# A change to a kernel

A Trainium2 kernel in raw Bass. Each change is traced through the code before it is run; then its result is given, and at the end why.

## The kernel

This version passes the check below.

~~~python
from contextlib import ExitStack
import numpy as np
import concourse.bass as bass
from concourse import mybir
BATCH, FEATS, DIM = 2048, 26, 128
HID1, HID2 = 512, 256
ONEHOT = [4, 6, 7, 9, 10, 15, 17, 19]
VECS = FEATS + 1
PAIRS = VECS * (VECS - 1) // 2
KT = 3
KP = PAIRS // KT
TILES = 16
P = 128
def build(nc, dense_t, ids, ids_t, tables, weights, y):
    fp32, fp32r, fp16, i32 = (mybir.dt.float32, mybir.dt.float32r, mybir.dt.float16, mybir.dt.int32)
    ALU, ACT = mybir.AluOpType, mybir.ActivationFunctionType
    TD, TQ = 2, 4
    DUOS, QUADS = TILES // TD, TILES // TQ
    DS, QS = TD * P, TQ * P
    RP = 125
    GATHERED = [f for f in reversed(range(FEATS)) if f not in ONEHOT]
    NH, NG = len(ONEHOT), len(GATHERED)
    CH = [tables[f].shape[0] // RP for f in ONEHOT]
    CH_AT = [sum(CH[:n]) for n in range(NH)]
    CH_MAX = max(CH)
    assert all(tables[f].shape[0] == RP * c for f, c in zip(ONEHOT, CH)) and NG % 2 == 0
    PER = 4
    PACKS = PER * NH
    PW = CH_MAX // PER
    assert all(c == CH_MAX for c in CH)
    RING = 6
    RAWS, HIGHS = 3, 2
    PARTS = 2
    FG = 2
    GROUPS = NG // FG
    ROWS_RING = 6
    M1, M2 = HID1 // P, HID2 // P
    GC = VECS - 1
    HALF = 16
    BL = 32
    PAD = BL - GC
    W1 = TD
    W2 = W1 + M1
    W3 = W2 + M2
    NW = W3 + 1
    ROWS_IN_A = 15
    ROWS_AFTER = {}
    for j in range(ROWS_IN_A):
        ROWS_AFTER.setdefault(max(j, 31 - 5 * (ROWS_IN_A - 1 - j) // 2), []).append(j)
    ROWS_AFTER_GRAM = {0: [15], 1: [16, 17]}
    TURN_AFTER = {RING - 1: [0, 1, 2], RING + 1: [3]}
    PAIRS_AFTER_GRAM = {2: 0, 3: 1}
    LAYER1_AFTER = {1: (0, 0), 3: (0, 1), 5: (0, 2), 7: (0, 3), 17: (1, 0), 19: (1, 1), 21: (1, 2), 23: (1, 3)}
    LAYER2_AFTER = {9: (0, 0), 11: (0, 1), 25: (1, 0), 27: (1, 1)}
    LAYER3_AFTER = {13: 0, 29: 1}
    PAIRS_AFTER = {14: 2, 15: 3}
    VEC_USES = 2 * GROUPS + 2 * TQ
    def rows_at(q, j):
        return VEC_USES * q + {15: 17, 16: 20, 17: 21}.get(j, j)
    def gram_at(q, t, h):
        return VEC_USES * q + {0: 15, 1: 18, 2: 22, 3: 24}[t] + h
    def place(v):
        return VECS - 1 - v
    def pairs_of(c, n):
        end = PAD + PAIRS - c * (c + 1) // 2
        return slice(end - 1, end - 1 - n if end > n else None, -1)
    ids_v = ids.rearrange("(p t) f -> p t f", t=TILES)
    ctx = ExitStack()
    with ctx:
        def sb(name, shape, dt=fp32):
            return ctx.enter_context(nc.sbuf_tensor(name, shape, dt))
        def bank(name):
            return ctx.enter_context(nc.psum_tensor(name, [P, 512], fp32))
        def sem(name):
            return ctx.enter_context(nc.semaphore(name))
        ids_all = sb("ids_all", [P, TILES, FEATS], i32)
        rows = sb("rows", [P, ROWS_RING, FG, TD, DIM])
        xT = sb("xT", [P, 2, QS])
        vecT = sb("vecT", [P, QS, VECS])
        parts = sb("parts", [RP, PARTS, sum(CH), DIM], fp32r)
        onehot = sb("onehot", [RP, RING, PW, QS], fp32r)
        idsT = sb("idsT", [NH, BATCH], fp16)
        ids_i = vecT[0:NH, :, :].rearrange("n s v -> n (s v)")[:, 0:BATCH].bitcast(i32)
        y_cols = sb("y_cols", [P, TILES])
        pick = sb("pick", [NH, NH, P], fp16)
        row_f = sb("row_f", [RP, CH_MAX])
        row_i = sb("row_i", [RP, CH_MAX], i32)
        ident = sb("ident", [P, P])
        late_len = max(2 * (PAD + PAIRS) + KT * DS + 3 * BL * GC + (M1 + M2) * DS, (RAWS + HIGHS) * CH_MAX * DIM)
        late = sb("late", [P, late_len])
        tables_at = [late[0:RP, n * CH_MAX * DIM:(n + 1) * CH_MAX * DIM] for n in range(RAWS + HIGHS)]
        raw, high = tables_at[:RAWS], tables_at[RAWS:]
        at = 0
        def late_view(n):
            nonlocal at
            at += n
            return late[:, at - n:at]
        pairs = late_view(2 * (PAD + PAIRS)).rearrange("p (t m) -> p t m", t=2)
        pairsT = late_view(KT * DS).rearrange("p (k s) -> p k s", k=KT)
        dots = late_view(2 * BL * GC).rearrange("p (t i c) -> p t i c", t=2, c=GC)
        turned = late_view(GC * BL).rearrange("p (c i) -> p c i", c=GC)
        h1 = late_view(M1 * DS).rearrange("p (m s) -> p m s", m=M1)
        h2 = late_view(M2 * DS).rearrange("p (m s) -> p m s", m=M2)
        w_all = sb("w_all", [P, weights.shape[1] - HID1])
        w1x = w_all[:, 0:HID1]
        w1x2 = h1[:, 0:HID1 // DS, :].rearrange("p m s -> p (m s)")
        w1p = w_all[0:KP, HID1:(1 + KT) * HID1].rearrange("p (k n) -> p k n", k=KT)
        w2_at = (1 + KT) * HID1
        w2_sb = w_all[:, w2_at:w2_at + M1 * HID2].rearrange("p (k n) -> p k n", k=M1)
        small = w2_at + M1 * HID2
        w3_sb = w_all[:, small:small + M2]
        b1_sb = w_all[:, small + M2:small + M2 + M1]
        b2_sb = w_all[:, small + M2 + M1:small + 2 * M2 + M1]
        vec_bank = [bank(f"vec_bank{n}") for n in range(2)]
        work_bank = [bank(f"work_bank{n}") for n in range(2)]
        sum_bank = [bank(f"sum_bank{n}") for n in range(2)]
        id_bank = [bank(f"id_bank{n}") for n in range(2)]
        ids_loaded = sem("ids_loaded")
        ids_t_loaded = sem("ids_t_loaded")
        raw_loaded = [sem(f"raw_loaded{n}") for n in range(RAWS)]
        x_loaded = [sem(f"x_loaded{n}") for n in range(2)]
        weights_loaded, w1x2_loaded = sem("weights_loaded"), sem("w1x2_loaded")
        gathered = [sem(f"gathered{n}") for n in range(ROWS_RING)]
        ones_set, ident_set, pick_set = sem("ones_set"), sem("ident_set"), sem("pick_set")
        rows_numbered, row_f_set = sem("rows_numbered"), sem("row_f_set")
        ids_cast = sem("ids_cast")
        masked, high_set, low_set = sem("masked"), sem("high_set"), sem("low_set")
        w1x_summed = sem("w1x_summed")
        vec_filled, vec_drained = sem("vec_filled"), sem("vec_drained")
        work_filled, work_drained = sem("work_filled"), sem("work_drained")
        sum_drained = sem("sum_drained")
        id_filled = sem("id_filled")
        x_copied = sem("x_copied")
        tile_turned, pairs_set = sem("tile_turned"), sem("pairs_set")
        pack_set, pack_done = sem("pack_set"), sem("pack_done")
        y_stored = sem("y_stored")
        block = ctx.enter_context(nc.Block())
        @block.sync
        def _(sp):
            sp.dma_start(ids_all[:], ids_v).then_inc(ids_loaded, 16)
            sp.dma_start(ids_i, ids_t).then_inc(ids_t_loaded, 16)
            def load_raw(n):
                if n >= RAWS:
                    sp.wait_ge(low_set, n - RAWS + 1)
                src = tables[ONEHOT[n]].rearrange("(p c) d -> p (c d)", c=CH[n])
                dst = raw[n % RAWS][:, 0:CH[n] * DIM]
                sp.dma_start(dst[0:120, :], src[0:120, :]).then_inc(raw_loaded[n % RAWS], 16)
                sp.dma_start(dst[120:RP, :], src[120:RP, :]).then_inc(raw_loaded[n % RAWS], 16)
            def load_x(q):
                if q >= 2:
                    sp.wait_ge(work_filled, NW * (2 * (q - 2) + 1) + W2)
                sp.dma_start(xT[:, q % 2, :], dense_t[:, q * QS:(q + 1) * QS]).then_inc(x_loaded[q % 2], 16)
            for n in range(RAWS):
                load_raw(n)
            load_x(0)
            for n in range(RAWS, NH):
                load_raw(n)
            sp.dma_start(w_all[:], weights[:, HID1:]).then_inc(weights_loaded, 16)
            sp.wait_ge(low_set, NH)
            sp.wait_ge(high_set, NH)
            sp.dma_start(w1x2, weights[:, 0:HID1]).then_inc(w1x2_loaded, 16)
            for q in range(1, QUADS):
                load_x(q)
            sp.wait_ge(work_drained, NW * DUOS)
            sp.dma_start(y.rearrange("(p t) o -> p (t o)", t=TILES), y_cols[:]).then_inc(y_stored, 16)
            sp.wait_ge(y_stored, 16)
        @block.gpsimd
        def _(pool):
            nc.gpsimd.memset(ident[:], 0.0).then_inc(ones_set, 1)
            nc.gpsimd.memset(pick[:], 0.0).then_inc(ones_set, 1)
            nc.gpsimd.iota(row_i[:], pattern=[[1, CH_MAX]], base=0, channel_multiplier=CH_MAX
                           ).then_inc(rows_numbered, 1)
            pool.wait_ge(ones_set, 2)
            nc.gpsimd.affine_select(out=ident[:], in_=ident[:], compare_op=ALU.not_equal, fill=1.0, base=0,
                                    pattern=[[-1, P]], channel_multiplier=1).then_inc(ident_set, 1)
            nc.gpsimd.affine_select(out=pick[:], in_=pick[:], compare_op=ALU.not_equal, fill=1.0, base=0,
                                    pattern=[[-1, NH], [0, P]], channel_multiplier=1).then_inc(pick_set, 1)
            pool.wait_ge(ids_loaded, 16)
            for g in range(DUOS * GROUPS):
                d, j = g // GROUPS, g % GROUPS
                if g >= ROWS_RING:
                    freed = g - ROWS_RING
                    pool.wait_ge(vec_filled, rows_at(freed // (2 * GROUPS), freed % (2 * GROUPS)) + 1)
                for n in range(FG):
                    f = GATHERED[FG * j + n]
                    for t in range(TD):
                        nc.gpsimd.indirect_dma_start(
                            rows[:, g % ROWS_RING, n, t, :], None, tables[f],
                            bass.IndirectOffsetOnAxis(ids_all[:, TD * d + t, f:f + 1], 0)
                        ).then_inc(gathered[g % ROWS_RING], 16)
        @block.vector
        def _(dve):
            dve.wait_ge(rows_numbered, 1)
            nc.vector.tensor_copy(row_f[:], row_i[:]).then_inc(row_f_set, 1)
            def split_table(n):
                size = CH[n] * DIM
                whole, top = raw[n % RAWS][:, 0:size], high[n % HIGHS][:, 0:size]
                dve.wait_ge(raw_loaded[n % RAWS], 32 * (n // RAWS + 1))
                if n >= HIGHS:
                    dve.wait_ge(high_set, n - HIGHS + 1)
                    dve.wait_ge(low_set, n - HIGHS + 1)
                nc.vector.tensor_scalar(top.bitcast(i32), whole.bitcast(i32), -4096, None, ALU.bitwise_and
                                        ).then_inc(masked, 1)
                dve.wait_ge(masked, n + 1)
                low = parts[:, 1, CH_AT[n]:CH_AT[n] + CH[n], :].rearrange("p c d -> p (c d)")
                nc.vector.tensor_tensor(low, whole, top, ALU.subtract).then_inc(low_set, 1)
            def set_pack(q, p):
                n, c0 = p // PER, (p % PER) * PW
                use = PACKS * q + p
                if p % PER == 0:
                    dve.wait_ge(id_filled, NH * q + n + 1)
                if use >= RING:
                    dve.wait_ge(pack_done, use - RING + 1)
                numbers = row_f[:, c0:c0 + PW]
                got = id_bank[(NH * q + n) % 2][0:RP, :]
                nc.vector.tensor_tensor(
                    onehot[:, use % RING, :, :],
                    bass.AP(got.tensor, got.offset, [got.ap[0], [0, PW], [1, QS]]),
                    bass.AP(numbers.tensor, numbers.offset, [numbers.ap[0], [1, PW], [0, QS]]),
                    ALU.is_equal).then_inc(pack_set, 1)
            def turn(q, t):
                tile = TQ * q + t
                dve.wait_ge(vec_drained, gram_at(q, t, 1) + 1)
                if tile:
                    dve.wait_ge(pairs_set, tile)
                nc.vector.transpose(turned.rearrange("p c i -> p (c i)"),
                                    dots[:, tile % 2, :, :].rearrange("p i c -> p c i")).then_inc(tile_turned, 1)
                if tile >= 2:
                    dve.wait_ge(work_filled, NW * ((tile - 2) // TD) + (tile - 2) % TD + 1)
                dve.wait_ge(tile_turned, tile + 1)
                for c in range(GC):
                    last = nc.vector.tensor_copy(pairs[:, tile % 2, pairs_of(c, c + 1)], turned[:, c, 0:c + 1])
                last.then_inc(pairs_set, 1)
            dve.wait_ge(ids_t_loaded, 16)
            nc.vector.tensor_copy(idsT[:], ids_i).then_inc(ids_cast, 1)
            dve.wait_ge(row_f_set, 1)
            dve.wait_ge(ids_cast, 1)
            for n in range(NH):
                split_table(n)
                for p in range(PER * n, PER * (n + 1)):
                    set_pack(0, p)
            dve.wait_ge(weights_loaded, 16)
            dve.wait_ge(w1x2_loaded, 16)
            nc.vector.tensor_tensor(w1x, w1x, w1x2, ALU.add).then_inc(w1x_summed, 1)
            for q in range(1, QUADS):
                for p in range(PACKS):
                    set_pack(q, p)
                    for t in TURN_AFTER.get(p, []):
                        turn(q - 1, t)
            for t in range(TQ):
                turn(QUADS - 1, t)
        @block.scalar
        def _(act):
            def set_high(n):
                act.wait_ge(masked, n + 1)
                nc.scalar.copy(parts[:, 0, CH_AT[n]:CH_AT[n] + CH[n], :].rearrange("p c d -> p (c d)"),
                               high[n % HIGHS][:, 0:CH[n] * DIM]).then_inc(high_set, 1)
            def copy_x(q):
                act.wait_ge(x_loaded[q % 2], 16 * (q // 2 + 1))
                if q:
                    act.wait_ge(vec_filled, gram_at(q - 1, TQ - 1, 1) + 1)
                else:
                    act.wait_ge(ids_cast, 1)
                nc.scalar.copy(vecT[:, :, place(0)], xT[:, q % 2, :]).then_inc(x_copied, 1)
            def drain_sum(q, n):
                use = NH * q + n
                act.wait_ge(pack_done, PER * use + PER)
                nc.scalar.copy(vecT[:, :, place(ONEHOT[n] + 1)], sum_bank[use % 2][:]).then_inc(sum_drained, 1)
            def drain_rows(q, j):
                use, s0 = rows_at(q, j), j // GROUPS * DS
                low, high_place = (place(GATHERED[FG * (j % GROUPS) + n] + 1) for n in range(FG))
                act.wait_ge(vec_filled, use + 1)
                nc.scalar.copy(vecT[:, s0:s0 + DS, low:high_place + 1:high_place - low].rearrange("d s v -> d v s"),
                               vec_bank[use % 2][:].rearrange("d (v s) -> d v s", v=FG)
                               ).then_inc(vec_drained, 1)
            def drain_gram(q, t, h):
                tile, use = TQ * q + t, gram_at(q, t, h)
                if h == 0 and tile >= 2:
                    act.wait_ge(tile_turned, tile - 1)
                act.wait_ge(vec_filled, use + 1)
                nc.scalar.copy(dots[:, tile % 2, h * HALF:(h + 1) * HALF, :],
                               vec_bank[use % 2][:, 0:HALF * GC].rearrange("p (i f) -> p i f", f=GC)
                               ).then_inc(vec_drained, 1)
            def drain_pairs(q, t):
                d, t2 = 2 * q + t // TD, t % TD
                use = NW * d + t2
                act.wait_ge(work_filled, use + 1)
                nc.scalar.copy(pairsT[0:KP, :, t2 * P:(t2 + 1) * P],
                               work_bank[use % 2][0:KP, 0:KT * P].rearrange("m (b s) -> m b s", b=KT)
                               ).then_inc(work_drained, 1)
            def drain_unit(d, at, m, h, b):
                if d == 0 and at == W1 and m == 0:
                    act.wait_ge(weights_loaded, 16)
                use = NW * d + at + m
                act.wait_ge(work_filled, use + 1)
                nc.scalar.activation(h[:, m, :], work_bank[use % 2][:, 0:DS], ACT.Relu,
                                     bias=b[:, m:m + 1]).then_inc(work_drained, 1)
            def drain_y(d):
                use = NW * d + W3
                act.wait_ge(work_filled, use + 1)
                nc.scalar.copy(y_cols[:, TD * d:TD * (d + 1)], work_bank[use % 2][:, 0:TD]).then_inc(work_drained, 1)
            def drain_mlp(q, p):
                if p in PAIRS_AFTER:
                    drain_pairs(q, PAIRS_AFTER[p])
                if p in LAYER1_AFTER:
                    d, m = LAYER1_AFTER[p]
                    drain_unit(2 * q + d, W1, m, h1, b1_sb)
                if p in LAYER2_AFTER:
                    d, m = LAYER2_AFTER[p]
                    drain_unit(2 * q + d, W2, m, h2, b2_sb)
                if p in LAYER3_AFTER:
                    drain_y(2 * q + LAYER3_AFTER[p])
            for n in range(HIGHS):
                set_high(n)
            for q in range(QUADS):
                if q:
                    copy_x(q)
                for p in range(PACKS):
                    if q == 0 and p % PER == 0 and p // PER + HIGHS < NH:
                        set_high(p // PER + HIGHS)
                    if p % PER == PER - 1:
                        drain_sum(q, p // PER)
                    for j in ROWS_AFTER.get(p, []):
                        drain_rows(q, j)
                    if q:
                        drain_mlp(q - 1, p)
                    elif p == 1:
                        copy_x(0)
                for t in range(TQ):
                    for h in range(2):
                        drain_gram(q, t, h)
                    for j in ROWS_AFTER_GRAM.get(t, []):
                        drain_rows(q, j)
                    if t in PAIRS_AFTER_GRAM:
                        drain_pairs(q, PAIRS_AFTER_GRAM[t])
            for p in range(PACKS):
                drain_mlp(QUADS - 1, p)
        @block.tensor
        def _(pe):
            def spread_ids(use):
                q, n = use // NH, use % NH
                if q >= QUADS:
                    return
                if use >= 2:
                    pe.wait_ge(pack_set, PER * (use - 1))
                nc.tensor.matmul(id_bank[use % 2][:], pick[:, n, :],
                                 idsT[:, q * QS:(q + 1) * QS], start=True, stop=True).then_inc(id_filled, 1)
            def lookup(q, p):
                n, c0 = p // PER, (p % PER) * PW
                use, into = PACKS * q + p, NH * q + n
                if q == 0 and p % PER == 0:
                    pe.wait_ge(high_set, n + 1)
                    pe.wait_ge(low_set, n + 1)
                if p % PER == 0 and into >= 2:
                    pe.wait_ge(sum_drained, into - 1)
                pe.wait_ge(pack_set, use + 1)
                for c in range(PW):
                    for part in range(PARTS):
                        last = nc.tensor.matmul(sum_bank[into % 2][:],
                                                parts[:, part, CH_AT[n] + c0 + c, :], onehot[:, use % RING, c, :],
                                                start=(p % PER == 0 and c == 0 and part == 0),
                                                stop=(p % PER == PER - 1 and c == PW - 1 and part == PARTS - 1))
                last.then_inc(pack_done, 1)
            def free_vec(use):
                if use >= 2:
                    pe.wait_ge(vec_drained, use - 1)
            def transpose_rows(q, j):
                use, into = 2 * GROUPS * q + j, rows_at(q, j)
                pe.wait_ge(gathered[use % ROWS_RING], 16 * FG * TD * (use // ROWS_RING + 1))
                free_vec(into)
                for n in range(FG):
                    for t in range(TD):
                        last = nc.tensor.transpose(vec_bank[into % 2][:, (n * TD + t) * P:(n * TD + t + 1) * P],
                                                   rows[:, use % ROWS_RING, n, t, :], ident[:])
                last.then_inc(vec_filled, 1)
            def gram(q, t, h):
                into = gram_at(q, t, h)
                free_vec(into)
                for i in range(HALF):
                    for j in range(4):
                        s = t * P + BL * j + h * HALF + i
                        last = nc.tensor.matmul(vec_bank[into % 2][BL * j:BL * j + GC, i * GC:(i + 1) * GC],
                                                vecT[:, s, 0:GC], vecT[:, s, 1:VECS], start=True, stop=True)
                last.then_inc(vec_filled, 1)
            def free_work(use):
                if use >= 2:
                    pe.wait_ge(work_drained, use - 1)
            def transpose_pairs(q, t):
                d, t2 = 2 * q + t // TD, t % TD
                use = NW * d + t2
                pe.wait_ge(pairs_set, TQ * q + t + 1)
                free_work(use)
                for b in range(KT):
                    last = nc.tensor.transpose(work_bank[use % 2][0:KP, b * P:(b + 1) * P],
                                               pairs[:, t2, PAD + b * KP:PAD + (b + 1) * KP], ident[:])
                last.then_inc(work_filled, 1)
            def layer1(d, m):
                use = NW * d + W1 + m
                free_work(use)
                cols, out = slice(m * P, (m + 1) * P), work_bank[use % 2][:, 0:DS]
                nc.tensor.matmul(out, w1x[:, cols], xT[:, d // 2 % 2, d % 2 * DS:(d % 2 + 1) * DS], start=True, stop=False)
                if m == 0:
                    pe.wait_ge(work_drained, NW * d + W1)
                for b in range(KT):
                    last = nc.tensor.matmul(out, w1p[:, b, cols], pairsT[0:KP, b, :],
                                            start=False, stop=(b == KT - 1))
                last.then_inc(work_filled, 1)
            def layer2(d, m):
                use = NW * d + W2 + m
                free_work(use)
                if m == 0:
                    pe.wait_ge(work_drained, NW * d + W2)
                for b in range(M1):
                    last = nc.tensor.matmul(work_bank[use % 2][:, 0:DS], w2_sb[:, b, m * P:(m + 1) * P],
                                            h1[:, b, :], start=(b == 0), stop=(b == M1 - 1))
                last.then_inc(work_filled, 1)
            def layer3(d):
                use = NW * d + W3
                pe.wait_ge(work_drained, use)
                for t in range(TD):
                    for b in range(M2):
                        last = nc.tensor.matmul(work_bank[use % 2][:, t:t + 1], h2[:, b, t * P:(t + 1) * P],
                                                w3_sb[:, b:b + 1], start=(b == 0), stop=(b == M2 - 1))
                last.then_inc(work_filled, 1)
            def mlp(q, p):
                if p in PAIRS_AFTER:
                    transpose_pairs(q, PAIRS_AFTER[p])
                if p in LAYER1_AFTER:
                    d, m = LAYER1_AFTER[p]
                    layer1(2 * q + d, m)
                if p in LAYER2_AFTER:
                    d, m = LAYER2_AFTER[p]
                    layer2(2 * q + d, m)
                if p in LAYER3_AFTER:
                    layer3(2 * q + LAYER3_AFTER[p])
            pe.wait_ge(pick_set, 1)
            pe.wait_ge(ids_cast, 1)
            spread_ids(0)
            spread_ids(1)
            pe.wait_ge(ident_set, 1)
            for q in range(QUADS):
                if q == 1:
                    pe.wait_ge(w1x_summed, 1)
                for p in range(PACKS):
                    if p % PER == 1:
                        spread_ids(NH * q + p // PER + 2)
                    lookup(q, p)
                    for j in ROWS_AFTER.get(p, []):
                        transpose_rows(q, j)
                    if q:
                        mlp(q - 1, p)
                pe.wait_ge(sum_drained, NH * (q + 1))
                pe.wait_ge(x_copied, q + 1)
                pe.wait_ge(vec_drained, rows_at(q, GROUPS - 1) + 1)
                for t in range(TQ):
                    if t == TD:
                        pe.wait_ge(vec_drained, rows_at(q, 2 * GROUPS - 1) + 1)
                    for h in range(2):
                        gram(q, t, h)
                    for j in ROWS_AFTER_GRAM.get(t, []):
                        transpose_rows(q, j)
                    if t in PAIRS_AFTER_GRAM:
                        transpose_pairs(q, PAIRS_AFTER_GRAM[t])
            for p in range(PACKS):
                mlp(QUADS - 1, p)
def kernel(**inputs):
    import concourse.bacc as bacc
    from concourse.bass_utils import run_bass_kernel_spmd
    nc = bacc.Bacc("TRN2", target_bir_lowering=False, num_devices=1)
    arrays, aps = {}, {}
    def add(name, a):
        a = np.ascontiguousarray(a)
        arrays[f"in_{name}"] = a
        aps[name] = nc.dram_tensor(f"in_{name}", a.shape, mybir.dt.from_np(a.dtype), kind="ExternalInput").ap()
    dense, ids = np.asarray(inputs["r_dense_features"]), np.asarray(inputs["ids"])
    add("dense_t", dense.reshape(P, TILES, DIM).transpose(2, 1, 0).reshape(DIM, BATCH))
    add("ids", ids)
    add("ids_t", ids.reshape(P, TILES, FEATS)[:, :, ONEHOT].transpose(2, 1, 0).reshape(len(ONEHOT), BATCH))
    for f in range(FEATS):
        add(f"tbl_{f}", inputs[f"tbl_{f}"])
    w1, w2, w3 = (np.asarray(inputs[f"W_top{n}"]) for n in (1, 2, 3))
    w1p = np.zeros((P, KT, HID1), w1.dtype)
    w1p[:KP] = w1[P:P + PAIRS].reshape(KT, KP, HID1).transpose(1, 0, 2)
    add("weights", np.concatenate([
        w1[P + PAIRS:P + PAIRS + P], w1[0:P], w1p.reshape(P, KT * HID1),
        w2.reshape(HID1 // P, P, HID2).transpose(1, 0, 2).reshape(P, HID1 // P * HID2),
        w3.reshape(HID2 // P, P).T, np.asarray(inputs["b_top1"]).reshape(HID1 // P, P).T,
        np.asarray(inputs["b_top2"]).reshape(HID2 // P, P).T], axis=1))
    y = nc.dram_tensor("out_y", (BATCH, 1), mybir.dt.float32, kind="ExternalOutput").ap()
    build(nc, aps["dense_t"], aps["ids"], aps["ids_t"], [aps[f"tbl_{f}"] for f in range(FEATS)], aps["weights"], y)
    return run_bass_kernel_spmd(nc, [arrays], core_ids=[0]).results[0]["out_y"]
~~~

## The check

Each version is built for the chip and then run in the instruction-level simulator with its race detector on. The run must end, and the outputs must be finite and agree with the reference within bounds. A version can fail by a data race, a semaphore race, a deadlock, NaN or inf, wrong values, a read of memory that it has not written, or a refusal by the build. The simulator fills memory that was never written with NaN and refuses most reads of bytes that still belong to an earlier tile.

## Change 1, to the kernel above

~~~diff
--- before.py
+++ after.py
@@ -28,16 +28,19 @@
     PACKS = PER * NH
     PW = CH_MAX // PER
     assert all(c == CH_MAX for c in CH)
-    RING = 6
+    RING = 4
     RAWS, HIGHS = 3, 2
     PARTS = 2
     FG = 2
     GROUPS = NG // FG
-    ROWS_RING = 6
+    ROWS_RING = 5
     M1, M2 = HID1 // P, HID2 // P
     GC = VECS - 1
-    HALF = 16
     BL = 32
+    GROUP = 4
+    RUNS = P // GROUP
+    SHARE = 4
+    GU = RUNS // SHARE
     PAD = BL - GC
     W1 = TD
     W2 = W1 + M1
@@ -47,24 +50,22 @@
     ROWS_AFTER = {}
     for j in range(ROWS_IN_A):
         ROWS_AFTER.setdefault(max(j, 31 - 5 * (ROWS_IN_A - 1 - j) // 2), []).append(j)
-    ROWS_AFTER_GRAM = {0: [15], 1: [16, 17]}
-    TURN_AFTER = {RING - 1: [0, 1, 2], RING + 1: [3]}
+    ROWS_AFTER_GRAM = {1: [15, 16, 17]}
+    TURN_AFTER_DRAIN, COPY_AFTER_DRAIN = 2, 5
+    PACKS_AHEAD = {2: 0, 5: 1}
     PAIRS_AFTER_GRAM = {2: 0, 3: 1}
     LAYER1_AFTER = {1: (0, 0), 3: (0, 1), 5: (0, 2), 7: (0, 3), 17: (1, 0), 19: (1, 1), 21: (1, 2), 23: (1, 3)}
     LAYER2_AFTER = {9: (0, 0), 11: (0, 1), 25: (1, 0), 27: (1, 1)}
     LAYER3_AFTER = {13: 0, 29: 1}
     PAIRS_AFTER = {14: 2, 15: 3}
-    VEC_USES = 2 * GROUPS + 2 * TQ
-    def rows_at(q, j):
-        return VEC_USES * q + {15: 17, 16: 20, 17: 21}.get(j, j)
-    def gram_at(q, t, h):
-        return VEC_USES * q + {0: 15, 1: 18, 2: 22, 3: 24}[t] + h
+    VEC_USES = 2 * GROUPS
+    def gram_at(q, t, k):
+        return GU * (TQ * q + t) + k
     def place(v):
         return VECS - 1 - v
     def pairs_of(c, n):
         end = PAD + PAIRS - c * (c + 1) // 2
         return slice(end - 1, end - 1 - n if end > n else None, -1)
-    ids_v = ids.rearrange("(p t) f -> p t f", t=TILES)
     ctx = ExitStack()
     with ctx:
         def sb(name, shape, dt=fp32):
@@ -76,12 +77,12 @@
         ids_all = sb("ids_all", [P, TILES, FEATS], i32)
         rows = sb("rows", [P, ROWS_RING, FG, TD, DIM])
         xT = sb("xT", [P, 2, QS])
-        vecT = sb("vecT", [P, QS, VECS])
+        vecT = sb("vecT", [P, QS, BL])
         parts = sb("parts", [RP, PARTS, sum(CH), DIM], fp32r)
         onehot = sb("onehot", [RP, RING, PW, QS], fp32r)
-        idsT = sb("idsT", [NH, BATCH], fp16)
-        ids_i = vecT[0:NH, :, :].rearrange("n s v -> n (s v)")[:, 0:BATCH].bitcast(i32)
-        y_cols = sb("y_cols", [P, TILES])
+        lines = sb("lines", [65, BATCH], fp16)
+        idsT = lines[0:NH, :]
+        y_half = [lines[32 * (h + 1):32 * (h + 1) + 1, :].bitcast(fp32) for h in range(2)]
         pick = sb("pick", [NH, NH, P], fp16)
         row_f = sb("row_f", [RP, CH_MAX])
         row_i = sb("row_i", [RP, CH_MAX], i32)
@@ -102,6 +103,7 @@
         h1 = late_view(M1 * DS).rearrange("p (m s) -> p m s", m=M1)
         h2 = late_view(M2 * DS).rearrange("p (m s) -> p m s", m=M2)
         w_all = sb("w_all", [P, weights.shape[1] - HID1])
+        ids_i = w_all[0:NH, 0:BATCH].bitcast(i32)
         w1x = w_all[:, 0:HID1]
         w1x2 = h1[:, 0:HID1 // DS, :].rearrange("p m s -> p (m s)")
         w1p = w_all[0:KP, HID1:(1 + KT) * HID1].rearrange("p (k n) -> p k n", k=KT)
@@ -114,6 +116,7 @@
         vec_bank = [bank(f"vec_bank{n}") for n in range(2)]
         work_bank = [bank(f"work_bank{n}") for n in range(2)]
         sum_bank = [bank(f"sum_bank{n}") for n in range(2)]
+        gram_bank = vec_bank + sum_bank
         id_bank = [bank(f"id_bank{n}") for n in range(2)]
         ids_loaded = sem("ids_loaded")
         ids_t_loaded = sem("ids_t_loaded")
@@ -127,6 +130,7 @@
         masked, high_set, low_set = sem("masked"), sem("high_set"), sem("low_set")
         w1x_summed = sem("w1x_summed")
         vec_filled, vec_drained = sem("vec_filled"), sem("vec_drained")
+        gram_filled, gram_low, gram_high = sem("gram_filled"), sem("gram_low"), sem("gram_high")
         work_filled, work_drained = sem("work_filled"), sem("work_drained")
         sum_drained = sem("sum_drained")
         id_filled = sem("id_filled")
@@ -137,7 +141,7 @@
         block = ctx.enter_context(nc.Block())
         @block.sync
         def _(sp):
-            sp.dma_start(ids_all[:], ids_v).then_inc(ids_loaded, 16)
+            sp.dma_start(ids_all[:], ids).then_inc(ids_loaded, 16)
             sp.dma_start(ids_i, ids_t).then_inc(ids_t_loaded, 16)
             def load_raw(n):
                 if n >= RAWS:
@@ -155,6 +159,7 @@
             load_x(0)
             for n in range(RAWS, NH):
                 load_raw(n)
+            sp.wait_ge(ids_cast, 1)
             sp.dma_start(w_all[:], weights[:, HID1:]).then_inc(weights_loaded, 16)
             sp.wait_ge(low_set, NH)
             sp.wait_ge(high_set, NH)
@@ -162,8 +167,10 @@
             for q in range(1, QUADS):
                 load_x(q)
             sp.wait_ge(work_drained, NW * DUOS)
-            sp.dma_start(y.rearrange("(p t) o -> p (t o)", t=TILES), y_cols[:]).then_inc(y_stored, 16)
-            sp.wait_ge(y_stored, 16)
+            for h in range(2):
+                sp.dma_start(y.rearrange("(p h t) o -> h p (t o)", p=P, h=2)[h:h + 1],
+                             y_half[h].rearrange("o (p t) -> o p t", p=P)).then_inc(y_stored, 16)
+            sp.wait_ge(y_stored, 32)
         @block.gpsimd
         def _(pool):
             nc.gpsimd.memset(ident[:], 0.0).then_inc(ones_set, 1)
@@ -179,8 +186,7 @@
             for g in range(DUOS * GROUPS):
                 d, j = g // GROUPS, g % GROUPS
                 if g >= ROWS_RING:
-                    freed = g - ROWS_RING
-                    pool.wait_ge(vec_filled, rows_at(freed // (2 * GROUPS), freed % (2 * GROUPS)) + 1)
+                    pool.wait_ge(vec_filled, g - ROWS_RING + 1)
                 for n in range(FG):
                     f = GATHERED[FG * j + n]
                     for t in range(TD):
@@ -190,6 +196,7 @@
                         ).then_inc(gathered[g % ROWS_RING], 16)
         @block.vector
         def _(dve):
+            nc.vector.memset(vecT[:, :, VECS:BL], 0.0)
             dve.wait_ge(rows_numbered, 1)
             nc.vector.tensor_copy(row_f[:], row_i[:]).then_inc(row_f_set, 1)
             def split_table(n):
@@ -218,19 +225,39 @@
                     bass.AP(got.tensor, got.offset, [got.ap[0], [0, PW], [1, QS]]),
                     bass.AP(numbers.tensor, numbers.offset, [numbers.ap[0], [1, PW], [0, QS]]),
                     ALU.is_equal).then_inc(pack_set, 1)
-            def turn(q, t):
-                tile = TQ * q + t
-                dve.wait_ge(vec_drained, gram_at(q, t, 1) + 1)
+            def turn(tile):
+                dve.wait_ge(gram_low, GU * (tile + 1))
+                dve.wait_ge(gram_high, GU * (tile + 1))
                 if tile:
                     dve.wait_ge(pairs_set, tile)
                 nc.vector.transpose(turned.rearrange("p c i -> p (c i)"),
                                     dots[:, tile % 2, :, :].rearrange("p i c -> p c i")).then_inc(tile_turned, 1)
+            def spread_pairs(tile):
                 if tile >= 2:
                     dve.wait_ge(work_filled, NW * ((tile - 2) // TD) + (tile - 2) % TD + 1)
                 dve.wait_ge(tile_turned, tile + 1)
                 for c in range(GC):
                     last = nc.vector.tensor_copy(pairs[:, tile % 2, pairs_of(c, c + 1)], turned[:, c, 0:c + 1])
                 last.then_inc(pairs_set, 1)
+            def drain_gram(q, t):
+                tile = TQ * q + t
+                if tile >= 2:
+                    dve.wait_ge(tile_turned, tile - 1)
+                for k in range(GU):
+                    use = gram_at(q, t, k)
+                    dve.wait_ge(gram_filled, use + 1)
+                    for j in range(2, GROUP):
+                        last = nc.vector.tensor_copy(
+                            dots[BL * j:BL * (j + 1), tile % 2, SHARE * k:SHARE * (k + 1), :],
+                            gram_bank[use % 4][BL * j:BL * (j + 1), :].rearrange("c (g n) -> c g n", g=SHARE)[
+                                :, :, BL * j + 1:BL * j + VECS])
+                    last.then_inc(gram_high, 1)
+                    if t == 0 and k in PACKS_AHEAD and q + 1 < QUADS:
+                        set_pack(q + 1, PACKS_AHEAD[k])
+                    if t and k == TURN_AFTER_DRAIN:
+                        turn(tile - 1)
+                    if t and k == COPY_AFTER_DRAIN:
+                        spread_pairs(tile - 1)
             dve.wait_ge(ids_t_loaded, 16)
             nc.vector.tensor_copy(idsT[:], ids_i).then_inc(ids_cast, 1)
             dve.wait_ge(row_f_set, 1)
@@ -242,13 +269,17 @@
             dve.wait_ge(weights_loaded, 16)
             dve.wait_ge(w1x2_loaded, 16)
             nc.vector.tensor_tensor(w1x, w1x, w1x2, ALU.add).then_inc(w1x_summed, 1)
-            for q in range(1, QUADS):
-                for p in range(PACKS):
-                    set_pack(q, p)
-                    for t in TURN_AFTER.get(p, []):
-                        turn(q - 1, t)
-            for t in range(TQ):
-                turn(QUADS - 1, t)
+            for q in range(QUADS):
+                if q:
+                    for p in range(RING, PACKS):
+                        set_pack(q, p)
+                for t in range(TQ):
+                    drain_gram(q, t)
+                if q + 1 < QUADS:
+                    for p in range(len(PACKS_AHEAD), RING):
+                        set_pack(q + 1, p)
+                turn(TQ * q + TQ - 1)
+                spread_pairs(TQ * q + TQ - 1)
         @block.scalar
         def _(act):
             def set_high(n):
@@ -258,29 +289,34 @@
             def copy_x(q):
                 act.wait_ge(x_loaded[q % 2], 16 * (q // 2 + 1))
                 if q:
-                    act.wait_ge(vec_filled, gram_at(q - 1, TQ - 1, 1) + 1)
-                else:
-                    act.wait_ge(ids_cast, 1)
-                nc.scalar.copy(vecT[:, :, place(0)], xT[:, q % 2, :]).then_inc(x_copied, 1)
+                    act.wait_ge(gram_filled, GU * TQ * q)
+                nc.scalar.copy(vecT[:, :, place(0)].rearrange("d (t i j) -> d t j i", t=TQ, j=GROUP),
+                               xT[:, q % 2, :].rearrange("d (t j i) -> d t j i", t=TQ, j=GROUP)
+                               ).then_inc(x_copied, 1)
             def drain_sum(q, n):
                 use = NH * q + n
                 act.wait_ge(pack_done, PER * use + PER)
                 nc.scalar.copy(vecT[:, :, place(ONEHOT[n] + 1)], sum_bank[use % 2][:]).then_inc(sum_drained, 1)
             def drain_rows(q, j):
-                use, s0 = rows_at(q, j), j // GROUPS * DS
+                use, s0 = VEC_USES * q + j, j // GROUPS * DS
                 low, high_place = (place(GATHERED[FG * (j % GROUPS) + n] + 1) for n in range(FG))
                 act.wait_ge(vec_filled, use + 1)
                 nc.scalar.copy(vecT[:, s0:s0 + DS, low:high_place + 1:high_place - low].rearrange("d s v -> d v s"),
                                vec_bank[use % 2][:].rearrange("d (v s) -> d v s", v=FG)
                                ).then_inc(vec_drained, 1)
-            def drain_gram(q, t, h):
-                tile, use = TQ * q + t, gram_at(q, t, h)
-                if h == 0 and tile >= 2:
+            def drain_gram(q, t):
+                tile = TQ * q + t
+                if tile >= 2:
                     act.wait_ge(tile_turned, tile - 1)
-                act.wait_ge(vec_filled, use + 1)
-                nc.scalar.copy(dots[:, tile % 2, h * HALF:(h + 1) * HALF, :],
-                               vec_bank[use % 2][:, 0:HALF * GC].rearrange("p (i f) -> p i f", f=GC)
-                               ).then_inc(vec_drained, 1)
+                for k in range(GU):
+                    use = gram_at(q, t, k)
+                    act.wait_ge(gram_filled, use + 1)
+                    for j in range(2):
+                        last = nc.scalar.copy(
+                            dots[BL * j:BL * (j + 1), tile % 2, SHARE * k:SHARE * (k + 1), :],
+                            gram_bank[use % 4][BL * j:BL * (j + 1), :].rearrange("c (g n) -> c g n", g=SHARE)[
+                                :, :, BL * j + 1:BL * j + VECS])
+                    last.then_inc(gram_low, 1)
             def drain_pairs(q, t):
                 d, t2 = 2 * q + t // TD, t % TD
                 use = NW * d + t2
@@ -298,7 +334,10 @@
             def drain_y(d):
                 use = NW * d + W3
                 act.wait_ge(work_filled, use + 1)
-                nc.scalar.copy(y_cols[:, TD * d:TD * (d + 1)], work_bank[use % 2][:, 0:TD]).then_inc(work_drained, 1)
+                t0 = TD * d % (TILES // 2)
+                nc.scalar.copy(y_half[2 * d // DUOS].rearrange("o (p t) -> o t p", p=P)[:, t0:t0 + TD, :],
+                               work_bank[use % 2][0:1, 0:DS].rearrange("o (t p) -> o t p", t=TD)
+                               ).then_inc(work_drained, 1)
             def drain_mlp(q, p):
                 if p in PAIRS_AFTER:
                     drain_pairs(q, PAIRS_AFTER[p])
@@ -316,8 +355,6 @@
                 if q:
                     copy_x(q)
                 for p in range(PACKS):
-                    if q == 0 and p % PER == 0 and p // PER + HIGHS < NH:
-                        set_high(p // PER + HIGHS)
                     if p % PER == PER - 1:
                         drain_sum(q, p // PER)
                     for j in ROWS_AFTER.get(p, []):
@@ -326,9 +363,10 @@
                         drain_mlp(q - 1, p)
                     elif p == 1:
                         copy_x(0)
+                    if q == 0 and p % PER == PER - 1 and p // PER + HIGHS < NH:
+                        set_high(p // PER + HIGHS)
                 for t in range(TQ):
-                    for h in range(2):
-                        drain_gram(q, t, h)
+                    drain_gram(q, t)
                     for j in ROWS_AFTER_GRAM.get(t, []):
                         drain_rows(q, j)
                     if t in PAIRS_AFTER_GRAM:
@@ -353,6 +391,8 @@
                     pe.wait_ge(low_set, n + 1)
                 if p % PER == 0 and into >= 2:
                     pe.wait_ge(sum_drained, into - 1)
+                if p == 0 and q:
+                    free_gram(gram_at(q, 0, 0) + 3)
                 pe.wait_ge(pack_set, use + 1)
                 for c in range(PW):
                     for part in range(PARTS):
@@ -361,27 +401,32 @@
                                                 start=(p % PER == 0 and c == 0 and part == 0),
                                                 stop=(p % PER == PER - 1 and c == PW - 1 and part == PARTS - 1))
                 last.then_inc(pack_done, 1)
-            def free_vec(use):
+            def free_gram(use):
+                pe.wait_ge(gram_low, use - 3)
+                pe.wait_ge(gram_high, use - 3)
+            def transpose_rows(q, j):
+                use = VEC_USES * q + j
+                pe.wait_ge(gathered[use % ROWS_RING], 16 * FG * TD * (use // ROWS_RING + 1))
                 if use >= 2:
                     pe.wait_ge(vec_drained, use - 1)
-            def transpose_rows(q, j):
-                use, into = 2 * GROUPS * q + j, rows_at(q, j)
-                pe.wait_ge(gathered[use % ROWS_RING], 16 * FG * TD * (use // ROWS_RING + 1))
-                free_vec(into)
+                if j == ROWS_IN_A:
+                    free_gram(gram_at(q, TD, 0) + 3)
                 for n in range(FG):
                     for t in range(TD):
-                        last = nc.tensor.transpose(vec_bank[into % 2][:, (n * TD + t) * P:(n * TD + t + 1) * P],
+                        last = nc.tensor.transpose(vec_bank[use % 2][:, (n * TD + t) * P:(n * TD + t + 1) * P],
                                                    rows[:, use % ROWS_RING, n, t, :], ident[:])
                 last.then_inc(vec_filled, 1)
-            def gram(q, t, h):
-                into = gram_at(q, t, h)
-                free_vec(into)
-                for i in range(HALF):
-                    for j in range(4):
-                        s = t * P + BL * j + h * HALF + i
-                        last = nc.tensor.matmul(vec_bank[into % 2][BL * j:BL * j + GC, i * GC:(i + 1) * GC],
-                                                vecT[:, s, 0:GC], vecT[:, s, 1:VECS], start=True, stop=True)
-                last.then_inc(vec_filled, 1)
+            def gram(q, t):
+                for k in range(GU):
+                    use = gram_at(q, t, k)
+                    if use >= 4:
+                        free_gram(use)
+                    for g in range(SHARE):
+                        s0 = t * P + (SHARE * k + g) * GROUP
+                        four = vecT[:, s0:s0 + GROUP, :].rearrange("d s v -> d (s v)")
+                        last = nc.tensor.matmul(gram_bank[use % 4][:, g * P:(g + 1) * P], four, four,
+                                                start=True, stop=True)
+                    last.then_inc(gram_filled, 1)
             def free_work(use):
                 if use >= 2:
                     pe.wait_ge(work_drained, use - 1)
@@ -417,10 +462,9 @@
             def layer3(d):
                 use = NW * d + W3
                 pe.wait_ge(work_drained, use)
-                for t in range(TD):
-                    for b in range(M2):
-                        last = nc.tensor.matmul(work_bank[use % 2][:, t:t + 1], h2[:, b, t * P:(t + 1) * P],
-                                                w3_sb[:, b:b + 1], start=(b == 0), stop=(b == M2 - 1))
+                for b in range(M2):
+                    last = nc.tensor.matmul(work_bank[use % 2][0:1, 0:DS], w3_sb[:, b:b + 1], h2[:, b, :],
+                                            start=(b == 0), stop=(b == M2 - 1))
                 last.then_inc(work_filled, 1)
             def mlp(q, p):
                 if p in PAIRS_AFTER:
@@ -451,12 +495,11 @@
                         mlp(q - 1, p)
                 pe.wait_ge(sum_drained, NH * (q + 1))
                 pe.wait_ge(x_copied, q + 1)
-                pe.wait_ge(vec_drained, rows_at(q, GROUPS - 1) + 1)
+                pe.wait_ge(vec_drained, VEC_USES * q + ROWS_IN_A)
                 for t in range(TQ):
                     if t == TD:
-                        pe.wait_ge(vec_drained, rows_at(q, 2 * GROUPS - 1) + 1)
-                    for h in range(2):
-                        gram(q, t, h)
+                        pe.wait_ge(vec_drained, VEC_USES * (q + 1))
+                    gram(q, t)
                     for j in ROWS_AFTER_GRAM.get(t, []):
                         transpose_rows(q, j)
                     if t in PAIRS_AFTER_GRAM:
@@ -474,8 +517,9 @@
         aps[name] = nc.dram_tensor(f"in_{name}", a.shape, mybir.dt.from_np(a.dtype), kind="ExternalInput").ap()
     dense, ids = np.asarray(inputs["r_dense_features"]), np.asarray(inputs["ids"])
     add("dense_t", dense.reshape(P, TILES, DIM).transpose(2, 1, 0).reshape(DIM, BATCH))
-    add("ids", ids)
-    add("ids_t", ids.reshape(P, TILES, FEATS)[:, :, ONEHOT].transpose(2, 1, 0).reshape(len(ONEHOT), BATCH))
+    ids = ids.reshape(4, P // 4, TILES, FEATS)
+    add("ids", ids.transpose(1, 0, 2, 3).reshape(P, TILES, FEATS))
+    add("ids_t", ids[:, :, :, ONEHOT].transpose(3, 2, 1, 0).reshape(len(ONEHOT), BATCH))
     for f in range(FEATS):
         add(f"tbl_{f}", inputs[f"tbl_{f}"])
     w1, w2, w3 = (np.asarray(inputs[f"W_top{n}"]) for n in (1, 2, 3))
~~~

### Trace

1. Hunks in order.
 - Constants: `RING` 6→4, `ROWS_RING` 6→5, `HALF` gone, new `GROUP=4`, `SHARE=4`, `GU=8`, `ROWS_AFTER_GRAM={1:[15,16,17]}`, `VEC_USES=18`.
 - Buffers: `vecT` gets 32 columns. `lines` holds `idsT` and `y_half`. `ids_i` moves into `w_all`.
 - PSUM: `gram_bank = vec_bank + sum_bank`, with new semaphores `gram_filled`, `gram_low`, `gram_high`.
 - SP: `wait_ge(ids_cast, 1)` before the weights, and two y stores.
 - Pool: simpler ring wait.
 - DVE: memset of pad columns, half of the gram drains, packs ahead, split `turn`/`spread_pairs`.
 - ACT: permuted `copy_x`, half of the gram drains, new `drain_y`, `set_high` moved.
 - PE: four-sample gram, `free_gram`, row-vector `layer3`.
 - Host: `ids` and `ids_t` permuted.

2. Sample order. Does each vector reach its sample? Host `ids.reshape(4, 32, 16, 26)` gives p=32j+i, and `transpose(1, 0, 2, 3)` puts it at location 4i+j. `ids_t` uses the same 4i+j order. `copy_x` writes `(t i j)` in `vecT` from `(t j i)` in `xT`, so location 4i+j gets x of p=32j+i. `gram` reads s0=t*128+4(4k+g), so block j of slot i=4k+g is p=32j+i. The drains put it at partitions 32j.., index i; the 32×32 transpose yields `turned[32j+i]`. `xT` and `pairsT` are therefore both in p order for layer 1. This closes.

3. Gram contents. The product of four samples is [128,128]; the diagonal block is rows 32j..32j+31, columns 32j+1..32j+26, which is 26 = `GC`. That agrees with the old `vecT[:, s, 1:VECS]`. Four slots of 128 fp32 fill one 2 KiB bank; each is a lone `start=True` matmul, so clearing bits harms no open sum.

4. Pad columns. Are columns 27..31 written before PE reads them? `nc.vector.memset(vecT[:, :, VECS:BL], 0.0)` has no increment. It is first on DVE; the Trainium skill describes VectorE as strict FIFO, with the next operation starting after the pipe empties absent special cases. Same-engine visibility is not at issue, since no DVE instruction reads the pad. `row_f` is copied later, then awaited by `dve.wait_ge(row_f_set, 1)`; PE's gram follows `pack_set` of 32 later instructions. ACT's first `vecT` write follows `set_high(0)`, which waits on `masked`. Ordered, and zeros rather than NaN reach the block.

5. Aliases. `ids_i` is rows 0..7, columns 0..2047 of `w_all` (3080 wide). DVE's cast reads it, and SP waits `ids_cast` before loading the weights. `y_half` uses partitions 32 and 64 of `lines`, apart from `idsT` on 0..7. Both start on quadrant boundaries; 2048 fp16 gives 1024 fp32 = 128×8.

6. PSUM hand-offs, q=0. Uses 0..3 go to vec0, vec1, sum0, sum1 after `sum_drained` 8 and `vec_drained` 15. Use 4 waits for both counts ≥1. After t=1, row 15 calls `free_gram(gram_at(0,2,0)+3)`, needing 16 and 16. Gram t=2 waits `vec_drained` 18. For q=1, `lookup(1,0)` waits for 32 and 32 before sum banks or the next vec transposes are used. Last group: use 124 waits for 121. All bank changes are covered.

7. Do ACT and DVE collide on a gram bank? ACT reads partitions 0..63 and DVE reads 64..127. The Trainium skill's PSUM page measures different quadrants of one bank as clean. PE rewrites only after both counters. This closes.

8. `dots`, `turned`, `pairs`. Tile T writes `dots[T%2]` after `tile_turned` ≥ T-1, on both engines. Turn(T-2) sits in DVE's drain of T-1 at k=2, or at the end of the previous q when T-2 is t=3. `turn` waits both gram counters, so DVE's own writes are awaited too. `spread_pairs(4q+2)`, in drain t=3 at k=5, waits for transpose of tile 4q; PE issues it after gram t=2, before gram t=3. Its `pairs_set` 4q+1 came in drain t=1. No cycle. Final `spread_pairs(4q+3)` waits for tile 4q+1's transpose, which follows gram t=3 and needs `pairs_set` 4q+2, set in drain t=2.

9. Can `RING=4` jam with the id banks? Before lookup 4m+1, `spread_ids(m+2)` waits for pack 4m+3, which needs `pack_done` 4m. PE has done 4m+1. At p=29 the bound is pack 31, needing 28 of 29 done. Packs ahead 0,1 of q+1 need `pack_done` 32(q+1)-3 and -2, and ids spread at p=25. Packs 2,3 follow the gram drains, before PE needs them. Pack 4 waits for lookup (q+1,0), released by the drains that precede it. This closes.

10. `set_high` moved later. `set_high(2)` now follows `drain_sum(0,0)` at p=3. DVE's `split_table(2)` follows packs 0..7, and pack 7 needs `pack_done` 4, available. `lookup(0,8)` waits `high_set` 3, whose ACT predecessors concern only p ≤ 3. `split_table(4)` needs `high_set` 3, which is also available. In general set_high(n) depends on sum n-2. No cycle.

11. Rows ring. Pool at g=5 waits `vec_filled` 1; `vec_filled` now counts rows only, so the row number is the use. Slots `use % 5` and the count `use // 5 + 1` agree; at g=71 the wait is 67. `copy_x` for q=3 waits `gram_filled` 96 = 3 quads × 32. Rows 15..17 write samples 256..511 while grams 0,1 read 0..255.

12. Output. `layer3` puts w3 (M=1) against h2 (N=256), giving [1,256] in t,p order. `drain_y` for d=5: half 1, t0=2, tiles 10 and 11. The store maps p*16+h*8+t, which is right. SP waits `work_drained` 72, then `y_stored` 32 for two DMAs.

13. Space. `vecT` grows 10240 bytes; `rows` loses 2048, `y_cols` 64, and `onehot` 2·PW·2048. PW comes from unseen table sizes. With PW=2 the sum is 64 bytes less. With PW=1 growth would be 4032, but `parts` is then half as large, far from the limit.

14. Weighing. No fault was found. The riskiest new access is gram's use of `sum_bank` and `vec_bank` shared with lookups and row transposes; `free_gram(gram_at(q, 0, 0) + 3)` and `if j == ROWS_IN_A:` close it. The unsignalled memset is second, closed by later DVE increments. The forecast is a pass, with residual doubt about the cross-engine cycles and the dtype-widening `bitcast`.

Verdict before the run: it passes the check (chance of passing: 86 in 100).

### Result

The version passed the check. It also gave the right result on a Trainium2 chip.

## Why change 1 passed

A near version deadlocked:

~~~text
DeadlockException: Deadlock detected!
simulate(): machine quiescent with 34 timeline(s) still parked — deadlock:
  core 0 I-1064: parked on SemWait { wait: SyncWait { sync_type: semaphore, id: 137, ant_name: Some("pack_done"), wait_mode: sem_ge_imm, wait_value: Some(4), wait_reg: None }, receive_overhead_ns: 7 }
  core 0 I-191: parked on SemWait { wait: SyncWait { sync_type: semaphore, id: 124, ant_name: Some("vec_filled"), wait_mode: sem_ge_imm, wait_value: Some(3), wait_reg: None }, receive_overhead_ns: 8 }
[cut]
~~~

From that version to this one:

~~~diff
--- before.py
+++ after.py
@@ -356,6 +356,4 @@
                     copy_x(q)
                 for p in range(PACKS):
-                    if q == 0 and p % PER == 0 and p // PER + HIGHS < NH:
-                        set_high(p // PER + HIGHS)
                     if p % PER == PER - 1:
                         drain_sum(q, p // PER)
@@ -366,4 +364,6 @@
                     elif p == 1:
                         copy_x(0)
+                    if q == 0 and p % PER == PER - 1 and p // PER + HIGHS < NH:
+                        set_high(p // PER + HIGHS)
                 for t in range(TQ):
                     drain_gram(q, t)
~~~

The riskiest move is `set_high` on ACT, because `RING` shrinks from 6 to 4. `set_high(2)` waits `masked` 3. DVE reaches that mask only after packs 0..7, and pack 7 waits `pack_done` use-RING+1 = 4.

The near version ran `set_high(2)` at p=0, ahead of `drain_rows(0, 0)`. PE finishes lookups 0, 1 and 2. At p=2, `transpose_rows(0, 2)` then waits `vec_drained` 1, which only that blocked drain gives. `pack_done` stays at 3, so DVE, ACT and PE wait in a ring. The message fits: it shows `pack_done` parked at 4. The `vec_filled` wait at 3 is likely Pool at g=7, with only rows 0 and 1 filled.

The passing line `if q == 0 and p % PER == PER - 1 and p // PER + HIGHS < NH:` stands after the drains of p=3. By then rows 0..2 are drained and lookups 0..3 can finish. For any n, pack 4n-1 needs `pack_done` 4(n-1), which is exactly the lookups through p=4(n-2)+3.

In the earlier kernel the old placement was safe because pack 7 needed only `pack_done` 2, and lookups 0 and 1 need no ACT drain. The rule, that a blocked wait holds back later instructions on its queue, rests on the code, the strict FIFO of the Trainium skill and the message.

The trace in hindsight. Step 10 decided it: "pack 7 needs `pack_done` 4, available", with `set_high(2)` after `drain_sum(0,0)`. Step 10 closes the cycle that caught the near version, without working out why the old position fails at `RING` 4. Step 14 ranked the shared gram banks as riskiest; that access held too. Step 13 rests on table sizes that are not printed, and its two cases recount to -64 and 4032 bytes. The simulator pass and the correct chip result settle the doubts left in step 14, the cross-engine cycles and the widening `bitcast`, for this version.

To carry over. When a ring between engines is made smaller, recompute which completion count each producer now needs, and check that every in-order queue issues the drains behind that count before it blocks on the producer's result.
